# A change to a kernel

A Trainium2 kernel in raw Bass. Each change is traced through the code before it is run; then its result is given, and at the end why.

## The inputs

From the reference program:

~~~python
kernel_name = 'mk_xattn_ffn_d1_seqx_r4_953d0d'
~~~

The reference program's inputs, by name, type and shape:

~~~text
x: float32 [16, 256, 256]
fside_BxSxS_0: float32 [16, 256, 256]
ctx_1024: float32 [16, 256, 256]
L0_xattn_Wq: float32 [256, 256]
L0_xattn_bq: float32 [256]
L0_xattn_Wk: float32 [256, 256]
L0_xattn_bk: float32 [256]
L0_xattn_Wv: float32 [256, 256]
L0_xattn_bv: float32 [256]
L0_xattn_Wp: float32 [256, 256]
L0_xattn_bp: float32 [256]
L0_ffn_w_router: float32 [256, 8]
L0_ffn_w_gating: float32 [256, 8]
L0_ffn_w_gate: float32 [8, 256, 1024]
L0_ffn_w_up: float32 [8, 256, 1024]
L0_ffn_w_down: float32 [8, 1024, 256]
~~~

## The kernel

This version passes the check below. Parts that the changes do not touch are left out, as marked.

~~~python
from contextlib import ExitStack
import concourse.bass as bass
from concourse import mybir
ALU = mybir.AluOpType
ACT = mybir.ActivationFunctionType
AX = mybir.AxisListType
F32 = mybir.dt.float32
F32R = mybir.dt.float32r
# ... lines 9 to 15 stand in the diff
def kernel_body(nc, x, ctx1, ctx2, Wq, bq, Wk, bk, Wv, bv, Wp, bp, w_router, w_gating,
                              w_gate, w_up, w_down, out):
    B, N, D = x.shape
    E, _, F = w_gate.shape
    HD = 16
    H = D // HD
    QT = N // P
    KC = 4
    NK = KC * P
# ... lines 25 to 35 stand in the diff
    DVE_LOW = (1, 3, 5, 7)
    SCALE = float(HD) ** -0.5
    T = B * N
    assert (N, D, H, B) == (256, 256, 16, 16) and F == 1024 and E == 8
# ... lines 40 to 42 left out
    FC = 2
    UF = FC * P
    UPE = F // UF
    EXPERT = F // P
    GROUP = E * EXPERT
    FSTEPS = GROUPS * GROUP
    UNITS = FSTEPS // FC
    ADDS = (E - 1) * DC
    FTURNS = FSTEPS // STEPS
    START = GB * STEPS + 19
# ... lines 53 to 58 stand in the diff
    x_v, c1_v, c2_v = rows(x), rows(ctx1), rows(ctx2)
    out_v = out.rearrange("b (t p) d -> p (b t) d", p=P)
    x1_v = d_x1.rearrange("(t p) d -> p t d", p=P)
    with ExitStack() as ctx:
        def sem(name):
            return ctx.enter_context(nc.semaphore(name))
        def sb(name, shape, dt=F32):
            return ctx.enter_context(nc.sbuf_tensor(name, shape, dt))
        def pb(name, shape, dt=F32):
            return ctx.enter_context(nc.psum_tensor(name, shape, dt))
        with ExitStack() as early:
            def raw(name, shape, dt=F32):
                return early.enter_context(nc.sbuf_tensor(name, shape, dt))
            wraw = raw("wraw", [P, 4, DC, D])
            rraw = raw("rraw", [P, DC, 2 * E])
        Pt = [sb(f"Pt{i}", [P, 2 * N]) for i in range(RING)]
# ... lines 75 to 88 stand in the diff
        ve = sb("ve", [P, QT])
        rstd = sb("rstd", [P, QT])
        XN = sb("XN", [P, QT, D])
        X2 = sb("X2", [P, QT, D])
        C1 = sb("C1", [P, QT, D])
# ... lines 94 to 105 stand in the diff
        VS = sb("VS", [P, KC, H, VW], BF16)
        vres = sb("vres", [P, KC, 4 * HD])
        negmax = sb("negmax", [P, 2, 4])
        avs = sb("avs", [P, OCT, HD])
        rsum = sb("rsum", [P, OCT])
        ATT = sb("ATT", [P, QT, D])
        X1 = sb("X1", [P, QT, D])
# ... lines 113 to 127 left out
        cwT = sb("cwT", [E, N])
# ... lines 129 to 132 left out
        ps_m = pb("ps_m", [P, 512])
        ps_g, ps_u = ps_s[1], ps_t[1]
        stage_w = sb("stage_w", [P, 3, 2, UF])
        W = [dict(g=(sb(f"wg_hi{n}", [P, DC, UF], F32R), sb(f"wg_lo{n}", [P, DC, UF], F32R)),
# ... lines 137 to 147 left out
        class Count:
            def __init__(self, name, per):
                self.sem, self.per = sem(name), per
# ... lines 151 to 156 left out
        d_ps = sem("d_ps"); wout_done = sem("wout_done"); acc_done = sem("acc_done")
# ... lines 158 to 163 stand in the diff
        xr_in = Count("xr_in", 16); xb_done = Count("xb_done", 1)
        x1_out = Count("x1_out", 16); cw_out = Count("cw_out", 16)
        st_done = Count("st_done", 2); mv_done = Count("mv_done", 5); ve_done = Count("ve_done", 1)
# ... lines 167 to 178 stand in the diff
        t_ps = Count("t_ps", 32); exp_done = Count("exp_done", 32)
        lo_dve = Count("lo_dve", STEPS // OCT * len(DVE_LOW)); lo_pool = Count("lo_pool", STEPS - lo_dve.per)
        av_ps = Count("av_ps", 32)
        avs_done = Count("avs_done", 4); rsum_done = Count("rsum_done", 4); att_done = Count("att_done", 4)
# ... lines 183 to 186 left out
        x2T_ps = Count("x2T_ps", 1); x2T_h = Count("x2T_h", 1); x2T_l = Count("x2T_l", 1)
        lg_ps = Count("lg_ps", 1); lgs_done = Count("lgs_done", 1); lmax_done = Count("lmax_done", 1); ldif_done = Count("ldif_done", 1)
        lexp_done = Count("lexp_done", 2); lsum_done = Count("lsum_done", 1)
# ... lines 190 to 202 stand in the diff
                if (self.b + d) * count.per + nth > 0:
                    eng.wait_ge(count.sem, (self.b + d) * count.per + nth)
            def at(self, d):
# ... lines 206 to 209 left out
        def wait_for(eng, counter, nth):
            if nth > 0:
                eng.wait_ge(counter, nth)
# ... lines 213 to 237 stand in the diff
            if b == -1:
                present = [(FIRST_AT[name][k] if name in FIRST_AT else s, name, k, d) for s, name, k, d in present]
# ... lines 240 to 256 left out
        def score_bank(j):
            return ps_s[0] if j - AHEAD >= START else ps_s[j % 2]
# ... lines 259 to 290 left out
        def by_dve(i):
# ... lines 292 to 304 stand in the diff
        block = ctx.enter_context(nc.Block())
        @block.sync
# ... lines 307 to 313 stand in the diff
                        load_bias(2)
                    if n == 3:
                        eng.dma_start(VF[:, QT:KC, :], one(c2_v, Turn(-1), 1)).then_inc(c2_in.sem, 16)
# ... lines 317 to 319 left out
                eng.dma_start(rraw[:, :, 0:E], w_router.rearrange("(c p) n -> p c n", p=P)).then_inc(w_in[4], 16)
# ... lines 321 to 326 stand in the diff
                for step in range(STEPS):
# ... lines 328 to 347 left out
                    if step == 24 and turn.has(-1):
                        turn.wait(eng, cwT_done, -1, 1)
                        eng.dma_start(d_cw[:, bass.ds((turn.b - 1) * N, N)], cwT[:]).then_inc(cw_out.sem, 16)
                    f = turn.f(step)
# ... lines 352 to 357 stand in the diff
                        batch = turn.closed * GB + (step - 24) // 2
                        eng.wait_ge(y_done, batch + 1)
                        eng.dma_start(out_v[:, bass.ds(batch * QT, QT), :],
                                      yt[batch % GB][:].rearrange("p (t n) -> p t n", n=D)).then_inc(y_out[batch % GB], 16)
# ... lines 362 to 403 left out
        def _(pe):
# ... lines 405 to 407 left out
            def project(ps, col, width, a, t, w):
                n, last = 0, 3 * DC - 1
                for act, wt in passes(a, w):
                    for c in range(DC):
                        mm = pe.matmul(ps[:, col:col + width], act[:, c, t * P:(t + 1) * P], wt[:, c, :],
                                       start=(n == 0), stop=(n == last))
                        n += 1
                return mm
# ... lines 416 to 422 left out
            def transpose_in(ps, src):
                for c in range(DC):
                    for t in range(QT):
# ... lines 426 to 433 stand in the diff
                if name == "xT":
                    turn.wait(pe, xn_done, 1, QT)
                    transpose_in(ps, XN).then_inc(xT_ps.sem, 1)
                elif name == "cT":
                    turn.wait(pe, c1_in, 1, 16)
                    if turn.b == -1:
                        pe.wait_ge(ident_done, 2)
                    transpose_in(ps, C1).then_inc(cT_ps.sem, 1)
                elif name == "q":
                    turn.wait(pe, xT_h, 1, 1)
# ... lines 444 to 484 stand in the diff
                elif name == "o":
                    turn.wait(pe, aT_h, -1, 1)
                    turn.wait(pe, aT_l, -1, 1)
                    if turn.b == 1:
                        pe.wait_ge(w_low, 5)
                    for t in range(QT):
                        mm = project(ps, t * D, D, (zT_hi, zT_lo), t, (wp_hi, wp_lo))
                    mm.then_inc(o_ps.sem, 1)
                elif name == "y":
                    g = turn.closed
                    pe.wait_ge(acc_done, ADDS * (g + 1))
                    for t in range(QT):
                        for c in range(DC):
                            mm = pe.transpose(ps[:, t * D + c * P:t * D + (c + 1) * P], acc[:, c, k, t * P:(t + 1) * P], ident[:])
# ... lines 499 to 563 left out
            def body(turn):
                for step in range(STEPS):
# ... lines 566 to 575 left out
                    for i in range(first, first + 4) if turn.has(d) and first % 4 == 0 else ():
# ... lines 577 to 586 left out
                        for kc in range(KC):
                            slot = (i // 4 * KC + kc) % RING
                            col = (h % 2) * N + qt * P
                            hi = Pt[slot][:].bitcast(BF16)
                            pe.matmul(a, hi[:, 2 * col + 1:2 * (col + P):2], VS[:, kc, h, :],
                                      start=(kc == 0), stop=False)
                            mm = pe.matmul(a, Pt_lo[slot][:, col:col + P], VS[:, kc, h, :],
                                           start=False, stop=(kc == KC - 1))
                        mm.then_inc(av_ps.sem, 1)
                    name, k, d, one, freed = misc(turn, step)
                    if name:
                        do_misc(turn, name, k, d, one, freed)
# ... lines 599 to 610 stand in the diff
                        pair, kc = i // KC, i % KC
                        if kc == 0:
                            turn.wait(pe, qm_done, 0, 2 * pair + 2)
# ... lines 614 to 620 stand in the diff
        def _(act):
# ... lines 622 to 629 left out
            def weights_high(n, unit):
                act.wait_ge(fw_in[n], 16 * (unit + 1))
                counter, per = ((g_ps, FC), (u_ps, FC), (d_ps, DC * FC))[n]
# ... lines 633 to 643 left out
                high_of(0)
# ... lines 645 to 659 stand in the diff
                    if f == 0:
# ... lines 661 to 667 left out
                    if (turn.b, step) in EARLY_WEIGHTS:
# ... lines 669 to 691 stand in the diff
                        if step == at + 2 and turn.has(d):
                            turn.wait(act, v_r, d, o + 1)
                            act.activation(v_part(o, 1), v_rest(), ACT.Copy).then_inc(v_2.sem, 1)
                    if step == 18 and turn.has(-1):
# ... lines 696 to 698 left out
                        for g, scale in enumerate((1.0, GATE_SCALE)):
                            act.activation(lexp[:, :, g, :], ldif[:, :, g, :], ACT.Exp,
                                           scale=scale).then_inc(lexp_done.sem, 1)
                    name, k, d, one, _ = misc(turn, step)
                    ps = bank(one) if name else None
# ... lines 704 to 710 stand in the diff
                        turn.wait(act, used[0], d - 1, used[1])
                        if name == "x2T":
                            wait_for(act, u_ps, GROUP * ((turn.b - 1) // GB - 1))
                        if name == "aT" and turn.has(0):
                            turn.wait(act, q_ps, 0, 1)
# ... lines 716 to 741 stand in the diff
                        act.activation(cwT[:], ps[0:E, 0:N], ACT.Copy).then_inc(cwT_done.sem, 1)
                    if turn.has(0):
                        i = step
                        turn.wait(act, t_ps, 0, i + 1)
# ... lines 746 to 751 left out
        def _(dve):
            parts = [(wkv_hi[:, :, 0:D], wkv_lo[:, :, 0:D], wraw[:, 0]), (wkv_hi[:, :, D:2 * D], wkv_lo[:, :, D:2 * D], wraw[:, 1]),
                     (wq_hi[:], wq_lo[:], wraw[:, 2]), (wp_hi[:], wp_lo[:], wraw[:, 3]), (wr[:, :, 0, :], wr[:, :, 1, :], rraw[:])]
# ... lines 755 to 761 stand in the diff
                                         op0=ALU.add, op1=ALU.mult).then_inc(gate_done, 1)
# ... lines 763 to 769 left out
            def weigh_output(f, c):
# ... lines 771 to 775 left out
                if e == 0:
                    wait_for(dve, y_ps, GB * g)
                    part = acc[:, c].rearrange("p k n -> p (k n)")
# ... lines 779 to 834 left out
            def body(turn):
                for step in range(STEPS):
# ... lines 837 to 839 left out
                    if f is not None and f + 1 < FSTEPS:
                        gate_of(f + 1)
# ... lines 842 to 850 stand in the diff
                        norm_stats(turn, 2, 23, step, X, x_in, st, mv, ve, st_done, mv_done, ve_done, rstd_done)
                    d, i = item_at(step, 1 - BEHIND)
                    if turn.has(d) and i % OCT == OCT - 1:
# ... lines 854 to 879 left out
                    ps = bank(one) if name else None
# ... lines 881 to 887 stand in the diff
                        turn.wait(dve, used[0], d - 1, used[1])
                        dve.tensor_tensor(lo[:], ps[:].rearrange("p (c n) -> p c n", n=N), hi[:].bitcast(F32),
                                          ALU.subtract).then_inc(lo_c.sem, 1)
                    if name == "y":
# ... lines 892 to 914 stand in the diff
                        dve.tensor_tensor(X1[:], ps[:].rearrange("p (t n) -> p t n", n=D), X1[:],
                                          ALU.add).then_inc(x1_done.sem, 1)
# ... lines 917 to 920 left out
                    if name == "lg":
                        parts = ps[:, 0:QT * 4 * E].rearrange("p (t s e) -> p t s e", t=QT, s=2)
                        lg = lgs[:].rearrange("p t (g e) -> p t g e", g=2)
# ... lines 924 to 944 left out
                    if turn.has(d) and by_dve(i):
                        turn.wait(dve, exp_done, d, i + 1)
                        slot = i % RING
# ... lines 948 to 951 left out
        def _(pool):
            pool.memset(ident[:], 0.0).then_inc(ident_done, 1)
            pool.wait_ge(ident_done, 1)
            pool.affine_select(out=ident[:], in_=ident[:], compare_op=ALU.not_equal, fill=1.0, base=0,
# ... lines 956 to 964 stand in the diff
            def take_off(turn, d, o, s, src, part_done, res, res_done):
                turn.wait(pool, part_done, d, o + 1)
                pool.tensor_tensor(res, src, v_part(o, s), ALU.subtract).then_inc(res_done.sem, 1)
            def weights_low(n, unit):
                hi, lo = W[unit % 2]["gud"[n]]
# ... lines 970 to 987 left out
            def body(turn):
                for step in range(STEPS):
                    d, i = item_at(step, AHEAD - 1)
                    if turn.has(d) and i % 4 == 3:
# ... lines 992 to 1005 left out
                        pool.tensor_tensor(rest, nm, cols[:, :, :, 2 * HD], ALU.subtract).then_inc(mq_m.sem, 1)
                        turn.wait(pool, mq_m, d, 2 * pair + 2)
                        pool.tensor_tensor(cols[:, :, :, 2 * HD + 2], rest, cols[:, :, :, 2 * HD + 1],
                                           ALU.subtract).then_inc(mq_l.sem, 1)
# ... lines 1010 to 1016 stand in the diff
                        turn.wait(pool, x2_done, -2, QT)
# ... lines 1018 to 1023 left out
                    if turn.has(d) and not by_dve(i):
                        turn.wait(pool, exp_done, d, i + 1)
                        slot = i % RING
                        pool.tensor_tensor(Pt_lo[slot][:], Pt[slot][:], Pt[slot][:].bitcast(BF16)[:, 1::2],
                                           ALU.subtract).then_inc(lo_pool.sem, 1)
                    for o, at, d in v_at(turn):
                        if step == at and turn.has(d):
                            turn.wait(pool, v_3, d, o)
# ... lines 1032 to 1052 stand in the diff
                    if f is not None:
                        weights_ahead(f)
# ... lines 1055 to 1079 left out
~~~

## The check

Each version is built for the chip and then run in the instruction-level simulator with its race detector on. The run must end, and the outputs must be finite and agree with the reference within bounds. A version can fail by a data race, a semaphore race, a deadlock, NaN or inf, wrong values, a read of memory that it has not written, or a refusal by the build. The simulator fills memory that was never written with NaN and refuses most reads of bytes that still belong to an earlier tile.

## Change 1, to the kernel above

~~~diff
--- before.py
+++ after.py
@@ -9,7 +9,7 @@
 F16 = mybir.dt.float16
 BF16 = mybir.dt.bfloat16
 P = 128
-SLOTS = 4
+ROWS = 32
 LN_EPS = 1e-5
 CW_EPS = 1e-9
 GATE_SCALE = 10.0
@@ -25,11 +25,12 @@
     DC = D // P
     STEPS = H * QT
     AHEAD = 8
-    QRING = 4
     BEHIND = 5
     RING = 8
     PAIRS = H // 2
-    HS = SLOTS * HD
+    HS = 2 * ROWS
+    TOP = 3 * ROWS
+    GP = PAIRS // 2
     VW = 3 * HD + 1
     OCT = 8
     NOCT = STEPS // OCT
@@ -53,6 +54,8 @@
     CLOSED = START // STEPS + GB
     assert FTURNS == GB * GROUPS
     d_x1 = nc.dram_tensor("d_x1", [T, D], F32, kind="Internal").ap()
+    d_k = nc.dram_tensor("d_k", [B, 2, D, NK], F32, kind="Internal").ap()
+    d_q = nc.dram_tensor("d_q", [B, 2, D, N], F32, kind="Internal").ap()
     d_cw = nc.dram_tensor("d_cw", [E, T], F32, kind="Internal").ap()
     def rows(a):
         return a.rearrange("b (t p) d -> b p t d", p=P)
@@ -75,14 +78,14 @@
         Pt_lo = [sb(f"Pt_lo{i}", [P, 2 * N], F16) for i in range(RING)]
         ident = sb("ident", [P, P])
         zeros = sb("zeros", [P, 4, 16])
-        ident_r = sb("ident_r", [P, P], F32R)
         ident_b = sb("ident_b", [P, P], BF16)
         neg_half = sb("neg_half", [P, QT])
         wq_hi, wq_lo = sb("wq_hi", [P, DC, D], F32R), sb("wq_lo", [P, DC, D], F32R)
         wkv_hi, wkv_lo = sb("wkv_hi", [P, DC, 2 * D], F32R), sb("wkv_lo", [P, DC, 2 * D], F32R)
         wp_hi, wp_lo = sb("wp_hi", [P, DC, D], F32R), sb("wp_lo", [P, DC, D], F32R)
         wr = sb("wr", [P, DC, 2, 2 * E], F32R)
-        bias = sb("bias", [P, 4, D])
+        bias = sb("bias", [P, 2, D])
+        bT = sb("bT", [P, 2, DC])
         X = sb("X", [P, QT, D])
         st = sb("st", [P, QT, 6])
         mv = sb("mv", [P, QT, 6])
@@ -94,12 +97,11 @@
         xT_hi, xT_lo = sb("xT_hi", [P, DC, N], F32R), sb("xT_lo", [P, DC, N], F32R)
         zT_hi, zT_lo = xT_hi, xT_lo
         cT_hi, cT_lo = sb("cT_hi", [P, DC, N], F32R), sb("cT_lo", [P, DC, N], F32R)
-        QF = sb("QF", [P, QT, D])
-        KVM = sb("KVM", [P, QT + KC, D])
-        KF, VF = KVM[:, 0:QT, :], KVM[:, QT:QT + KC, :]
-        qstack = sb("qstack", [P, QT * H, SLOTS, HD], F32R)
-        kstack = sb("kstack", [P, KC * H, SLOTS, HD], F32R)
-        QTs = sb("QTs", [P, QRING, 2, N], F32R)
+        VF = sb("VF", [P, KC, D])
+        qT_hi, qT_lo = sb("qT_hi", [P, DC, N], F32R), sb("qT_lo", [P, DC, N], F32R)
+        kT_hi, kT_lo = sb("kT_hi", [P, DC, NK], F32R), sb("kT_lo", [P, DC, NK], F32R)
+        QTs = sb("QTs", [P, PAIRS, 2, N], F32R)
+        key_rows = sb("key_rows", [P, NK])
         mq = [sb(f"mq{i}", [P, QT, P], BF16) for i in range(2)]
         mrest = sb("mrest", [P, 4])
         KTs = sb("KTs", [P, PAIRS, NK], F32R)
@@ -158,6 +160,7 @@
         y_ps = sem("y_ps"); y_done = sem("y_done")
         x1t_in = [sem(f"x1t_in{k}") for k in range(GB)]; y_out = [sem(f"y_out{k}") for k in range(GB)]
         w_in = [sem(f"w_in{n}") for n in range(5)]; b_in = [sem(f"b_in{m}") for m in range(4)]; b_scaled = sem("b_scaled")
+        rows_in = sem("rows_in"); rows_clear = sem("rows_clear")
         ident_done = sem("ident_done"); const_ready = sem("const_ready")
         w_high = sem("w_high"); w_low = sem("w_low")
         x_in = Count("x_in", 16); c1_in = Count("c1_in", 16); c2_in = Count("c2_in", 16)
@@ -167,12 +170,13 @@
         rstd_done = Count("rstd_done", 1); xn_done = Count("xn_done", 2)
         xT_ps = Count("xT_ps", 1); xT_h = Count("xT_h", 1); xT_l = Count("xT_l", 1)
         cT_ps = Count("cT_ps", 1); cT_h = Count("cT_h", 1); cT_l = Count("cT_l", 1)
-        q_ps = Count("q_ps", 1); q_done = Count("q_done", 1)
-        kv_ps = Count("kv_ps", 2); kv_done = Count("kv_done", 2)
-        qs_h = Count("qs_h", 1); qs_l = Count("qs_l", 1)
-        ks_h = Count("ks_h", 1); ks_l = Count("ks_l", 1); ms_h = Count("ms_h", 1); ms_l = Count("ms_l", 1)
-        qT_ps = Count("qT_ps", 8); qT_done = Count("qT_done", 16)
-        kT_ps = Count("kT_ps", 8); kT_done = Count("kT_done", 8)
+        q_ps = Count("q_ps", 1); q_h = Count("q_h", 2); q_l = Count("q_l", 2)
+        k_ps = Count("k_ps", 1); k_h = Count("k_h", 2); k_l = Count("k_l", 2)
+        k_out = Count("k_out", 32); q_out = Count("q_out", 32)
+        m_ps = Count("m_ps", 1); m_h = Count("m_h", 1); m_l = Count("m_l", 1)
+        v_ps = Count("v_ps", 1); v_done = Count("v_done", 1)
+        k_in = [Count(f"k_in{g}", 16 * 3) for g in range(2)]
+        q_in = [Count(f"q_in{g}", 16 * 7) for g in range(2)]
         v_1 = Count("v_1", 4); v_r = Count("v_r", 4); v_2 = Count("v_2", 4); v_3 = Count("v_3", 4)
         s_ps = Count("s_ps", 32); max_done = Count("max_done", 32)
         mq_h = Count("mq_h", 8); mq_m = Count("mq_m", 16); mq_l = Count("mq_l", 8); qm_ps = Count("qm_ps", 8); qm_done = Count("qm_done", 16)
@@ -190,13 +194,12 @@
         cprod_done = Count("cprod_done", 1); csum_done = Count("csum_done", 2)
         cden_done = Count("cden_done", 1); crec_done = Count("crec_done", 1); cw_done = Count("cw_done", 1)
         cwT_ps = Count("cwT_ps", 1); cwT_done = Count("cwT_done", 1)
-        CONSTS = 9
+        CONSTS = 7
         LAST = (START + FSTEPS) // STEPS
         class Turn:
             def __init__(self, b):
                 self.b = b
                 self.closed = (b - CLOSED) // GB if b >= CLOSED and (b - CLOSED) % GB == 0 else None
-                self.qs_at, self.ks_at, self.ms_at = (10, 8, 5) if b == -1 else (18, 12, 13)
             def has(self, d):
                 return 0 <= self.b + d < B
             def wait(self, eng, count, d, nth):
@@ -213,25 +216,18 @@
         def turns(body):
             for b in range(-2, LAST + 1):
                 body(Turn(b))
-        ITEMS = [(0, "kT", 5, 0), (1, "kT", 6, 0), (2, "qq", 1, 0), (3, "cT", 0, 1), (4, "kT", 7, 0), (5, "aT", 0, -1),
-                 (6, "qq", 2, 0), (8, "o", 0, -1), (9, "kv", 0, 1), (10, "qq", 3, 0), (11, "kv", 1, 1), (13, "xT", 0, 1),
-                 (14, "qq", 4, 0), (15, "x2T", 0, -1), (16, "q", 0, 1), (17, "lg", 0, -1), (18, "qq", 5, 0), (19, "kT", 0, 1),
-                 (20, "kT", 1, 1), (21, "y", 0, 0), (22, "qq", 6, 0), (23, "cwT", 0, -1), (24, "y", 1, 0), (25, "kT", 2, 1),
-                 (26, "qq", 7, 0), (27, "kT", 3, 1), (28, "kT", 4, 1), (30, "qq", 0, 1)]
-        FIRST_AT = {"cT": (1,), "xT": (2,), "kv": (4, 6), "q": (9,)}
-        def q_ahead(k, d):
-            return (k + 2) % PAIRS, d + (k + 2) // PAIRS
+        ITEMS = [(1, "cT", 0, 1), (2, "qm", 1, 0), (4, "k", 0, 1), (5, "aT", 0, -1), (6, "qm", 2, 0), (8, "o", 0, -1),
+                 (9, "v", 0, 1), (10, "qm", 3, 0), (11, "xT", 0, 1), (12, "m", 0, 1), (13, "q", 0, 1), (14, "qm", 4, 0),
+                 (15, "x2T", 0, -1), (17, "lg", 0, -1), (18, "qm", 5, 0), (21, "y", 0, 0), (22, "qm", 6, 0),
+                 (23, "cwT", 0, -1), (24, "y", 1, 0), (26, "qm", 7, 0), (30, "qm", 0, 1)]
+        FIRST_AT = {"cT": (1,), "xT": (2,), "k": (4,), "m": (6,), "q": (7,), "v": (9,)}
         def released(b, name, k, d):
             turn = Turn(b)
             if name == "y":
                 return [] if turn.closed is None else [(y_done, turn.closed * GB + k + 1)]
-            if name == "qq":
-                ahead, da = q_ahead(k, d)
-                freed = [(d, qm_done, 2 * k + 2), (da, qT_done, 2 * ahead + 2)]
-                return [(count.sem, (b + at) * count.per + nth) for at, count, nth in freed if turn.has(at)]
-            count, nth = {"kT": (kT_done, k + 1), "kv": (kv_done, k + 1), "xT": (xT_l, 1), "cT": (cT_l, 1), "aT": (aT_l, 1),
-                          "x2T": (x2T_l, 1), "q": (q_done, 1), "o": (x1_done, 1), "lg": (ldif_done, 1),
-                          "cwT": (cwT_done, 1)}[name]
+            count, nth = {"qm": (qm_done, 2 * k + 2), "k": (k_l, 2), "m": (m_l, 1), "v": (v_done, 1), "xT": (xT_l, 1),
+                          "cT": (cT_l, 1), "aT": (aT_l, 1), "x2T": (x2T_l, 1), "q": (q_l, 2), "o": (x1_done, 1),
+                          "lg": (ldif_done, 1), "cwT": (cwT_done, 1)}[name]
             return [(count.sem, (b + d) * count.per + nth)] if turn.has(d) else []
         def items_of(b):
             present = [(s, name, k, d) for s, name, k, d in ITEMS if released(b, name, k, d)]
@@ -292,13 +288,6 @@
             return i % OCT in DVE_LOW
         def low_parts(i, dve):
             return sum(by_dve(j) == dve for j in range(i))
-        def slots(stack, t, a, b, step):
-            return stack[:, t * H:(t + QT) * H, a:b:step, :]
-        def heads_twice(flat):
-            v = flat.rearrange("p t (h d) -> p (t h) d", d=HD)
-            return v.unsqueeze(2).broadcast_to([P, QT * H, 2, HD])
-        def heads(flat):
-            return flat.rearrange("p t (h d) -> p (t h) d", d=HD)
         def raw_weights(n):
             w = stage_w[:, n]
             return w.rearrange("p c (k n) -> p (c k) n", n=D) if n == 2 else w
@@ -307,7 +296,12 @@
         def _(eng):
             def first_loads():
                 def load_bias(m):
-                    eng.dma_start(bias[:, m], (bq, bk, bv, bp)[m].rearrange("(o n) -> o n", o=1).broadcast_to([P, D])).then_inc(b_in[m], 16)
+                    if m < 2:
+                        for c in range(DC):
+                            eng.dma_start(bT[:, m, c:c + 1], (bq, bk)[m][bass.ds(c * P, P)].rearrange("(p o) -> p o", o=1)).then_inc(b_in[m], 16)
+                    else:
+                        eng.dma_start(bias[:, m - 2], (bv, bp)[m - 2].rearrange("(o n) -> o n", o=1)
+                                      .broadcast_to([P, D])).then_inc(b_in[m], 16)
                 for n, w in enumerate((Wk, Wv, Wq, Wp)):
                     if n == 2:
                         load_bias(1)
@@ -321,6 +315,35 @@
                 eng.dma_start(rraw[:, :, E:2 * E], w_gating.rearrange("(c p) n -> p c n", p=P)).then_inc(w_in[4], 16)
                 for n in range(3):
                     load_weights(n, 0)
+                eng.wait_ge(const_ready, CONSTS)
+                eng.dma_start(KTs[TOP:P].bitcast(F32), key_rows[TOP:P].unsqueeze(1).broadcast_to([ROWS, PAIRS, NK])).then_inc(rows_in, 16)
+            def store_keys(turn, d):
+                turn.wait(eng, k_l, d, 2)
+                turn.wait(eng, m_l, d, 1)
+                for n, part in enumerate((kT_hi, kT_lo)):
+                    eng.dma_start(d_k[turn.b + d, n].rearrange("(c p) n -> p c n", p=P), part[:].bitcast(F32)).then_inc(k_out.sem, 16)
+            def store_queries(turn, d):
+                turn.wait(eng, q_l, d, 2)
+                for n, part in enumerate((qT_hi, qT_lo)):
+                    eng.dma_start(d_q[turn.b + d, n].rearrange("(c p) n -> p c n", p=P), part[:].bitcast(F32)).then_inc(q_out.sem, 16)
+            def place_keys(turn, d, g):
+                turn.wait(eng, k_out, d, 32)
+                turn.wait(eng, t_ps, d - 1, 2 * OCT * (g + 1))
+                for slot, part in enumerate((0, 1, 0)):
+                    eng.dma_start(KTs[slot * ROWS:(slot + 1) * ROWS, g * GP:(g + 1) * GP, :].bitcast(F32),
+                                  d_k[turn.b + d, part, bass.ds(g * P, P)].rearrange("(a r) n -> r a n", r=ROWS)).then_inc(k_in[g].sem, 16)
+            def place_queries(turn, d, g):
+                turn.wait(eng, q_out, d, 32)
+                turn.wait(eng, t_ps, d - 1, 2 * OCT * (g + 1))
+                if turn.b == -1:
+                    eng.wait_ge(const_ready, CONSTS)
+                pairs = slice(g * GP, (g + 1) * GP)
+                for slot, part in enumerate((0, 0, 1)):
+                    src = d_q[turn.b + d, part, bass.ds(g * P, P)].rearrange("(a h r) n -> h r a n", h=2, r=HD)
+                    for h in range(2):
+                        r = slot * ROWS + h * HD
+                        eng.dma_start(QTs[r:r + HD, pairs, h, :].bitcast(F32), src[h]).then_inc(q_in[g].sem, 16)
+                eng.dma_start(QTs[TOP:TOP + 3, pairs].bitcast(F32), QTs[TOP + 3:TOP + 6, pairs].bitcast(F32)).then_inc(q_in[g].sem, 16)
             def one(v, turn, d):
                 return v[turn.at(d)].rearrange("o p t d -> p (o t) d")
             def body(turn):
@@ -352,6 +375,19 @@
                     if f is not None:
                         weights_ahead(f)
                         combine_ahead(f)
+                    first = turn.b == -1
+                    if turn.has(1) and step == (10 if first else 14):
+                        store_keys(turn, 1)
+                    if turn.has(1) and step == (10 if first else 15):
+                        store_queries(turn, 1)
+                    if turn.has(1) and step == (11 if first else 17):
+                        place_keys(turn, 1, 0)
+                    if turn.has(1) and step == (11 if first else 19):
+                        place_queries(turn, 1, 0)
+                    if turn.has(0) and step == 1:
+                        place_keys(turn, 0, 1)
+                    if turn.has(0) and step == 3:
+                        place_queries(turn, 0, 1)
                     if step in (10, 12) and turn.closed is not None:
                         load_residual(turn.closed, (step - 10) // 2)
                     if step in (24, 26) and turn.closed is not None:
@@ -426,8 +462,16 @@
                         mm = pe.transpose(ps[:, c * N + t * P:c * N + (t + 1) * P],
                                           src[:, t, c * P:(c + 1) * P], ident[:])
                 return mm
-            def stack_block(stack, t, pair):
-                return stack[:, t * H + 2 * pair:t * H + 2 * pair + 2].rearrange("p h s d -> p (h s d)")
+            def project_across(ps, col, a, w):
+                (act, act_lo), (wt, wt_lo) = a, w
+                for m in range(DC):
+                    n, last = 0, 3 * DC - 1
+                    for tok, half in ((act, wt), (act, wt_lo), (act_lo, wt)):
+                        for c in range(DC):
+                            mm = pe.matmul(ps[:, m * N:(m + 1) * N], half[:, c, col + m * P:col + (m + 1) * P], tok[:, c, :],
+                                           start=(n == 0), stop=(n == last))
+                            n += 1
+                return mm
             def do_misc(turn, name, k, d, one, freed):
                 ps = bank(one)
                 wait_all(pe, freed)
@@ -444,41 +488,31 @@
                     turn.wait(pe, xT_l, 1, 1)
                     if turn.b == -1:
                         pe.wait_ge(w_low, 3)
-                    for t in range(QT):
-                        mm = project(ps, t * D, D, (xT_hi, xT_lo), t, (wq_hi, wq_lo))
-                    mm.then_inc(q_ps.sem, 1)
-                elif name == "kv":
+                    project_across(ps, 0, (xT_hi, xT_lo), (wq_hi, wq_lo)).then_inc(q_ps.sem, 1)
+                elif name == "k":
+                    turn.wait(pe, cT_h, 1, 1)
+                    turn.wait(pe, cT_l, 1, 1)
+                    if turn.b == -1:
+                        pe.wait_ge(w_low, 1)
+                    project_across(ps, 0, (cT_hi, cT_lo), (wkv_hi, wkv_lo)).then_inc(k_ps.sem, 1)
+                elif name == "m":
+                    turn.wait(pe, c2_in, 1, 16)
+                    transpose_in(ps, VF[:, QT:KC, :]).then_inc(m_ps.sem, 1)
+                elif name == "v":
                     turn.wait(pe, cT_h, 1, 1)
                     turn.wait(pe, cT_l, 1, 1)
                     if turn.b == -1:
                         pe.wait_ge(w_low, 2)
-                    project(ps, 0, 2 * D, (cT_hi, cT_lo), k, (wkv_hi, wkv_lo)).then_inc(kv_ps.sem, 1)
-                elif name == "kT":
+                    for t in range(QT):
+                        mm = project(ps, t * D, D, (cT_hi, cT_lo), t, (wkv_hi[:, :, D:2 * D], wkv_lo[:, :, D:2 * D]))
+                    mm.then_inc(v_ps.sem, 1)
+                elif name == "qm":
                     if turn.b == -1:
-                        pe.wait_ge(ident_done, 4)
-                        pe.wait_ge(const_ready, CONSTS)
-                    if k == 0:
-                        for count in (ks_h, ks_l, ms_h, ms_l):
-                            turn.wait(pe, count, 1, 1)
-                    for t in range(KC):
-                        mm = pe.transpose(ps[:, t * P:(t + 1) * P].bitcast(F32R), stack_block(kstack, t, k),
-                                          ident_r[:])
-                    mm.then_inc(kT_ps.sem, 1)
-                elif name == "qq":
-                    if turn.has(d):
-                        turn.wait(pe, mq_l, d, k + 1)
-                        for t in range(QT):
-                            mm = pe.matmul(ps[:, t * P:(t + 1) * P], mq[k % 2][:, t, :], ident_b[:], start=True, stop=True)
-                        mm.then_inc(qm_ps.sem, 1)
-                    pair, da = q_ahead(k, d)
-                    if turn.has(da):
-                        if pair == 0:
-                            turn.wait(pe, qs_h, da, 1)
-                            turn.wait(pe, qs_l, da, 1)
-                        for t in range(QT):
-                            mm = pe.transpose(ps[:, N + t * P:N + (t + 1) * P].bitcast(F32R),
-                                              stack_block(qstack, t, pair), ident_r[:])
-                        mm.then_inc(qT_ps.sem, 1)
+                        pe.wait_ge(ident_done, 3)
+                    turn.wait(pe, mq_l, d, k + 1)
+                    for t in range(QT):
+                        mm = pe.matmul(ps[:, t * P:(t + 1) * P], mq[k % 2][:, t, :], ident_b[:], start=True, stop=True)
+                    mm.then_inc(qm_ps.sem, 1)
                 elif name == "aT":
                     turn.wait(pe, att_done, -1, NOCT)
                     transpose_in(ps, ATT).then_inc(aT_ps.sem, 1)
@@ -599,12 +633,15 @@
                     d, i = item_at(step, AHEAD)
                     if turn.has(d):
                         h, qt = i // QT, i % QT
-                        if i % 4 == 0:
-                            turn.wait(pe, kT_done, d, h // 2 + 1)
-                            turn.wait(pe, qT_done, d, 2 * (h // 2) + 2)
+                        if i % (4 * GP) == 0:
+                            g = i // (4 * GP)
+                            if turn.b + d == 0:
+                                pe.wait_ge(rows_in, 16)
+                            turn.wait(pe, k_in[g], d, k_in[g].per)
+                            turn.wait(pe, q_in[g], d, q_in[g].per)
                         j = (turn.b + d) * STEPS + i
                         wait_scores_read(pe, j)
-                        pe.matmul(score_bank(j)[:], QTs[:, h // 2 % QRING, h % 2, qt * P:(qt + 1) * P],
+                        pe.matmul(score_bank(j)[:], QTs[:, h // 2, h % 2, qt * P:(qt + 1) * P],
                                   KTs[:, h // 2, :], start=True, stop=True).then_inc(s_ps.sem, 1)
                     if turn.has(0):
                         i = step
@@ -614,7 +651,7 @@
                         j = turn.b * STEPS + i
                         wait_keys_read(pe, j)
                         pe.matmul(key_bank(j)[:], KTs[:, pair, kc * P:(kc + 1) * P],
-                                  QTs[:, pair % QRING].rearrange("p h n -> p (h n)"),
+                                  QTs[:, pair].rearrange("p h n -> p (h n)"),
                                   start=True, stop=True).then_inc(t_ps.sem, 1)
             turns(body)
         @block.scalar
@@ -645,15 +682,11 @@
             parts = [(wkv_hi[:, :, 0:D], wraw[:, 0]), (wkv_hi[:, :, D:2 * D], wraw[:, 1]), (wq_hi[:], wraw[:, 2]),
                      (wp_hi[:], wraw[:, 3]), (wr[:, :, 0, :], rraw[:])]
             act.wait_ge(ident_done, 2)
-            act.activation(ident_r[:], ident[:], ACT.Copy).then_inc(ident_done, 1)
             act.activation(ident_b[:], ident[:], ACT.Copy).then_inc(ident_done, 1)
-            act.wait_ge(const_ready, 2)
-            act.activation(QTs[:].rearrange("p r h n -> p (r h n)"), zeros[:, 0, 0:1].broadcast_to([P, QRING * 2 * N]),
-                           ACT.Copy).then_inc(const_ready, 1)
             def split_high(n):
                 hi, raw = parts[n]
                 act.wait_ge(w_in[n], 32 if n == 4 else 16)
-                act.activation(hi, raw, ACT.Copy).then_inc(w_high, 1)
+                act.activation(hi, raw, ACT.Copy, scale=SCALE if n == 2 else 1.0).then_inc(w_high, 1)
             def body(turn):
                 for step in range(STEPS):
                     f = turn.f(step)
@@ -669,23 +702,10 @@
                         weights_high(*EARLY_WEIGHTS[turn.b, step])
                     for n in HIGH_AT.get((turn.b, step), ()):
                         split_high(n)
-                    if step == turn.qs_at and turn.has(1):
-                        turn.wait(act, q_done, 1, 1)
-                        turn.wait(act, qT_ps, 0, PAIRS)
-                        act.activation(slots(qstack, 0, 0, 2, 1), heads_twice(QF[:]), ACT.Copy).then_inc(qs_h.sem, 1)
-                    if step == turn.ks_at and turn.has(1):
-                        turn.wait(act, kv_done, 1, QT)
-                        turn.wait(act, kT_ps, 0, PAIRS)
-                        act.activation(slots(kstack, 0, 0, 4, 3), heads_twice(KF), ACT.Copy).then_inc(ks_h.sem, 1)
-                    if step == turn.ms_at and turn.has(1):
-                        turn.wait(act, c2_in, 1, 16)
-                        turn.wait(act, kT_ps, 0, PAIRS)
-                        act.activation(slots(kstack, QT, 0, 4, 3), heads_twice(VF[:, QT:KC, :]),
-                                       ACT.Copy).then_inc(ms_h.sem, 1)
                     for o, at, d in v_at(turn):
                         if step == at and turn.has(d):
                             if o == 0:
-                                turn.wait(act, kv_done, d, QT)
+                                turn.wait(act, v_done, d, 1)
                                 turn.wait(act, c2_in, d, 16)
                             turn.wait(act, av_ps, d - 1, OCT * (o + 1))
                             act.activation(v_part(o, 0), v_source(o), ACT.Copy).then_inc(v_1.sem, 1)
@@ -704,7 +724,7 @@
                     if name in ("xT", "cT", "aT", "x2T"):
                         d, full, hi, out_c, used = {
                             "xT": (1, xT_ps, xT_hi, xT_h, (q_ps, 1)),
-                            "cT": (1, cT_ps, cT_hi, cT_h, (kv_ps, QT)),
+                            "cT": (1, cT_ps, cT_hi, cT_h, (v_ps, 1)),
                             "aT": (-1, aT_ps, zT_hi, aT_h, (o_ps, 1)),
                             "x2T": (-1, x2T_ps, tokens(turn.b - 1)[0], x2T_h, (lg_ps, 1))}[name]
                         turn.wait(act, full, d, 1)
@@ -716,26 +736,24 @@
                         if name == "xT" and turn.has(-1):
                             turn.wait(act, o_ps, -1, 1)
                         act.activation(hi[:], ps[:].rearrange("p (c n) -> p c n", n=N), ACT.Copy).then_inc(out_c.sem, 1)
-                    if name == "kT":
-                        turn.wait(act, kT_ps, d, k + 1)
-                        turn.wait(act, t_ps, d - 1, 4 * k + 4)
-                        act.activation(KTs[:, k, :], ps[:], ACT.Copy).then_inc(kT_done.sem, 1)
-                    if name == "qq":
-                        pair, da = q_ahead(k, d)
+                    if name in ("k", "q"):
+                        full, hi, out_c, b_at, used = {"k": (k_ps, kT_hi, k_h, 1, k_out), "q": (q_ps, qT_hi, q_h, 0, q_out)}[name]
                         if turn.b == -1:
-                            act.wait_ge(const_ready, CONSTS)
-                        if turn.has(da):
-                            turn.wait(act, qT_ps, da, pair + 1)
-                        if turn.has(d):
-                            turn.wait(act, qm_ps, d, k + 1)
-                            for h in range(2):
-                                top = slice(HS * h + 2 * HD, HS * h + 2 * HD + 3)
-                                act.activation(QTs[top, k % QRING, h, :], ps[top, 0:N], ACT.Copy).then_inc(qm_done.sem, 1)
-                        if turn.has(da):
-                            turn.wait(act, t_ps, da, KC * (pair - QRING + 1))
-                            for h in range(2):
-                                r = slice(HS * h, HS * h + HS)
-                                act.activation(QTs[r, pair % QRING, h, :], ps[r, N:2 * N], ACT.Copy).then_inc(qT_done.sem, 1)
+                            act.wait_ge(*((b_in[1], 32) if name == "k" else (b_scaled, 1)))
+                        turn.wait(act, full, 1, 1)
+                        turn.wait(act, used, 0, 32)
+                        for m in range(DC):
+                            act.activation(hi[:, m, 0:N], ps[:, m * N:(m + 1) * N], ACT.Identity,
+                                           bias=bT[:, b_at, m:m + 1]).then_inc(out_c.sem, 1)
+                    if name == "m":
+                        turn.wait(act, m_ps, 1, 1)
+                        turn.wait(act, k_out, 0, 32)
+                        act.activation(kT_hi[:, :, N:NK], ps[:].rearrange("p (c n) -> p c n", n=N), ACT.Copy).then_inc(m_h.sem, 1)
+                    if name == "qm":
+                        turn.wait(act, qm_ps, d, k + 1)
+                        for h in range(2):
+                            act.activation(QTs[TOP:TOP + 3, k, h, :], ps[HS * h + ROWS:HS * h + ROWS + 3, 0:N],
+                                           ACT.Copy).then_inc(qm_done.sem, 1)
                     if name == "cwT":
                         turn.wait(act, cwT_ps, -1, 1)
                         turn.wait(act, cw_out, -2, 16)
@@ -755,7 +773,8 @@
             def split_low(n):
                 hi, lo, raw = parts[n]
                 dve.wait_ge(w_high, n + 1)
-                dve.tensor_tensor(lo, raw, hi.bitcast(F32), ALU.subtract).then_inc(w_low, 1)
+                dve.scalar_tensor_tensor(out=lo, in0=raw, scalar=SCALE if n == 2 else 1.0, in1=hi.bitcast(F32),
+                                         op0=ALU.mult, op1=ALU.subtract).then_inc(w_low, 1)
             def gate_of(f):
                 dve.wait_ge(tanh_done, f + 1)
                 dve.scalar_tensor_tensor(out=hf[:], in0=hf[:], scalar=1.0, in1=ps_g[:],
@@ -842,9 +861,12 @@
                         hidden_of(f + 1)
                     for n in LOW_AT.get((turn.b, step), ()):
                         split_low(n)
-                    if turn.b == -1 and step == 8:
-                        dve.wait_ge(b_in[0], 16)
-                        dve.tensor_scalar(bias[:, 0], bias[:, 0], SCALE, None, ALU.mult).then_inc(b_scaled, 1)
+                    if turn.b == -2 and step == 0:
+                        dve.wait_ge(rows_clear, 1)
+                        dve.memset(key_rows[TOP:TOP + 3, :], 1.0).then_inc(const_ready, 1)
+                    if turn.b == -1 and step == 4:
+                        dve.wait_ge(b_in[0], 32)
+                        dve.tensor_scalar(bT[:, 0], bT[:, 0], SCALE, None, ALU.mult).then_inc(b_scaled, 1)
                     if turn.has(-1):
                         norm_stats(turn, -1, 9, step, X1, x1_done, st2, mv2, ve2, st2_done, mv2_done, ve2_done, rstd2_done)
                     if turn.has(2):
@@ -881,7 +903,7 @@
                     if name in ("xT", "cT", "aT", "x2T"):
                         d, hi, lo, hi_c, lo_c, used = {
                             "xT": (1, xT_hi, xT_lo, xT_h, xT_l, (q_ps, 1)),
-                            "cT": (1, cT_hi, cT_lo, cT_h, cT_l, (kv_ps, QT)),
+                            "cT": (1, cT_hi, cT_lo, cT_h, cT_l, (v_ps, 1)),
                             "aT": (-1, zT_hi, zT_lo, aT_h, aT_l, (o_ps, 1)),
                             "x2T": (-1, *tokens(turn.b - 1), x2T_h, x2T_l, (lg_ps, 1))}[name]
                         turn.wait(dve, hi_c, d, 1)
@@ -892,23 +914,29 @@
                         dve.wait_ge(y_ps, turn.closed * GB + k + 1)
                         dve.wait_ge(x1t_in[k], 16 * (turn.closed + 1))
                         dve.tensor_tensor(yt[k][:], ps[:], yt[k][:], ALU.add).then_inc(y_done, 1)
-                    if name == "kv":
-                        turn.wait(dve, kv_ps, 1, k + 1)
-                        if k == 0:
-                            turn.wait(dve, ks_l, 0, 1)
-                            turn.wait(dve, v_3, 0, NOCT)
-                            if turn.b == -1:
-                                dve.wait_ge(b_in[1], 16)
-                                dve.wait_ge(b_in[2], 16)
-                        dve.tensor_tensor(KVM[:, k:k + QT + 1:QT, :], ps[:].rearrange("p (s n) -> p s n", n=D), bias[:, 1:3, :],
-                                          ALU.add).then_inc(kv_done.sem, 1)
-                    if name == "q":
-                        turn.wait(dve, q_ps, 1, 1)
-                        turn.wait(dve, qs_l, 0, 1)
-                        dve.wait_ge(b_scaled, 1)
-                        dve.scalar_tensor_tensor(out=QF[:], in0=ps[:].rearrange("p (t n) -> p t n", n=D), scalar=SCALE,
-                                                 in1=bias[:, 0:1, :].broadcast_to([P, QT, D]),
-                                                 op0=ALU.mult, op1=ALU.add).then_inc(q_done.sem, 1)
+                    if name in ("k", "q"):
+                        hi, lo, hi_c, lo_c, b_at, used = {"k": (kT_hi, kT_lo, k_h, k_l, 1, k_out),
+                                                          "q": (qT_hi, qT_lo, q_h, q_l, 0, q_out)}[name]
+                        if turn.b == -1:
+                            dve.wait_ge(*((b_in[1], 32) if name == "k" else (b_scaled, 1)))
+                        turn.wait(dve, used, 0, 32)
+                        for m in range(DC):
+                            turn.wait(dve, hi_c, 1, m + 1)
+                            dve.scalar_tensor_tensor(out=lo[:, m, 0:N], in0=ps[:, m * N:(m + 1) * N], scalar=bT[:, b_at, m:m + 1],
+                                                     in1=hi[:, m, 0:N].bitcast(F32), op0=ALU.add,
+                                                     op1=ALU.subtract).then_inc(lo_c.sem, 1)
+                    if name == "m":
+                        turn.wait(dve, m_h, 1, 1)
+                        turn.wait(dve, k_out, 0, 32)
+                        dve.tensor_tensor(kT_lo[:, :, N:NK], ps[:].rearrange("p (c n) -> p c n", n=N),
+                                          kT_hi[:, :, N:NK].bitcast(F32), ALU.subtract).then_inc(m_l.sem, 1)
+                    if name == "v":
+                        turn.wait(dve, v_ps, 1, 1)
+                        turn.wait(dve, v_3, 0, NOCT)
+                        if turn.b == -1:
+                            dve.wait_ge(b_in[2], 16)
+                        dve.tensor_tensor(VF[:, 0:QT, :], ps[:].rearrange("p (t n) -> p t n", n=D),
+                                          bias[:, 0:1, :].broadcast_to([P, QT, D]), ALU.add).then_inc(v_done.sem, 1)
                     if name == "o":
                         turn.wait(dve, o_ps, -1, 1)
                         turn.wait(dve, xb_done, -1, 1)
@@ -956,9 +984,8 @@
                                pattern=[[-1, P]], channel_multiplier=1).then_inc(ident_done, 1)
             pool.memset(neg_half[:], -0.5).then_inc(const_ready, 1)
             pool.memset(zeros[:], 0.0).then_inc(const_ready, 1)
-            pool.memset(kstack[:, :, 2, 3:HD].bitcast(F32), 0.0).then_inc(const_ready, 1)
-            pool.memset(kstack[:, :, 2, 0:3].bitcast(F32), 1.0).then_inc(const_ready, 1)
-            pool.memset(qstack[:, :, 2, :].bitcast(F32), 0.0).then_inc(const_ready, 1)
+            pool.memset(key_rows[:], 0.0).then_inc(rows_clear, 1)
+            pool.memset(QTs[:].bitcast(F32), 0.0).then_inc(const_ready, 1)
             pool.memset(VS[:, :, :, 3 * HD:VW], 1.0).then_inc(const_ready, 1)
             for m in mq:
                 pool.memset(m[:], 0.0).then_inc(const_ready, 1)
@@ -1010,7 +1037,7 @@
                     if step == 4 and turn.has(-1):
                         turn.wait(pool, xr_in, -1, 16)
                         pool.wait_ge(b_in[3], 16)
-                        pool.tensor_tensor(X1[:], X1[:], bias[:, 3:4, :].broadcast_to([P, QT, D]),
+                        pool.tensor_tensor(X1[:], X1[:], bias[:, 1:2, :].broadcast_to([P, QT, D]),
                                            ALU.add).then_inc(xb_done.sem, 1)
                     if step == 12 and turn.has(-1):
                         turn.wait(pool, ve2_done, -1, 1)
@@ -1032,21 +1059,6 @@
                             take_off(turn, d, o, 0, v_source(o), v_1, v_rest(), v_r)
                         if step == at + 2 and turn.has(d):
                             take_off(turn, d, o, 1, v_rest(), v_2, v_part(o, 2), v_3)
-                    if step == turn.qs_at and turn.has(1):
-                        turn.wait(pool, qs_h, 1, 1)
-                        pool.tensor_tensor(slots(qstack, 0, 3, 4, 1)[:, :, 0, :], heads(QF[:]),
-                                           slots(qstack, 0, 0, 1, 1)[:, :, 0, :].bitcast(F32),
-                                           ALU.subtract).then_inc(qs_l.sem, 1)
-                    if step == turn.ks_at and turn.has(1):
-                        turn.wait(pool, ks_h, 1, 1)
-                        pool.tensor_tensor(slots(kstack, 0, 1, 2, 1)[:, :, 0, :], heads(KF),
-                                           slots(kstack, 0, 0, 1, 1)[:, :, 0, :].bitcast(F32),
-                                           ALU.subtract).then_inc(ks_l.sem, 1)
-                    if step == turn.ms_at and turn.has(1):
-                        turn.wait(pool, ms_h, 1, 1)
-                        pool.tensor_tensor(slots(kstack, QT, 1, 2, 1)[:, :, 0, :], heads(VF[:, QT:KC, :]),
-                                           slots(kstack, QT, 0, 1, 1)[:, :, 0, :].bitcast(F32),
-                                           ALU.subtract).then_inc(ms_l.sem, 1)
                     f = turn.f(step)
                     if (turn.b, step) in EARLY_WEIGHTS:
                         weights_low(*EARLY_WEIGHTS[turn.b, step])
~~~

### Trace

1. Hunks in order.
   - Constants: `ROWS = 32`, `HS = 64`, `TOP = 96`, `GP = 4`; `QRING` is dropped.
   - New DRAM tensors `d_k`, `d_q`.
   - SBUF: `ident_r`, `QF`, `KVM`, `qstack`, `kstack` go. `VF`, `qT_*`, `kT_*`, `key_rows`, `bT` come. `QTs` grows to 8 pairs and `bias` shrinks to 2.
   - Semaphores: `rows_in`, `rows_clear`, `k_*`, `q_*`, `m_*`, `v_*`, `k_in`, `q_in`; `CONSTS` 9 to 7.
   - `ITEMS`, `FIRST_AT`, `released` are rewritten.
   - Sync gets store and place DMAs. PE gets `project_across` and the items k, m, v, qm. ACT and DVE get matching splits; the stack copies are removed.

2. Space. Removed per partition: 8 KiB qstack, 16 KiB kstack, 2 KiB QF, 2 KiB of KVM, 0.5 KiB ident_r, 2 KiB bias. Added: 8 KiB QTs, 4 KiB qT, 8 KiB kT, 2 KiB key_rows, a few bytes of bT. The result is about 8.5 KiB smaller.

3. `const_ready`. Pool gives neg_half, zeros, QTs, VS and two mq, making 6; DVE's `memset(key_rows[TOP:TOP + 3, :], 1.0)` makes 7, equal to `CONSTS`. DVE waits `rows_clear`, incremented after Pool's first two memsets, so its increment cannot replace those. `ident_done` is 2 from Pool plus one `ident_b`, and PE waits 3. Both counts agree.

4. Do first loads deadlock? Sync waits `const_ready` 7 after issuing its loads. DVE supplies its increment at turn -2, step 0, needing only Pool's opening memset. Sync then fills `KTs[96:128]` and increments `rows_in`. PE waits `rows_in` 16 before batch 0's first score. This also carries the constant ordering for QTs, VS and mq that the removed PE wait gave. The first qm is at step 30, after the score at step 24.

5. Data layout. For g = 1, `d_q[..., 128:256]` splits as a=4, h=2, r=16; destination `QTs[r:r+16, 4:8, h, :]` is [16, 4, 256], matching `src[h]`. KTs takes [32, 4, 512] from `(a r) n`. Query slots are hi, hi, lo and key slots hi, lo, hi: the products are hi·hi, hi·lo, lo·hi. The other head's 16 rows stay at Pool's zero. In every DMA here the partition dimension is dim 0, as the Trainium skill's SBUF page demands.

6. The max rows. Scores need `QTs[96:99]` zero, yet the previous batch left its maxima there. The seventh query DMA copies rows 99:102, never written after the memset, over 96:99. Its count is 6 + 1 = 7 DMAs, 112, equal to `16 * 7`. ACT later writes 96:99 after `qm_ps`, behind `mq_l`, the maxima, the scores and `q_in`. Its input starts at partition 32 or 96, where `cols[..., 2 * HD]` puts the maxima. With rows 96:99 of the keys at 1.0 the sums are right.

7. Reuse of KTs and QTs. Placing group 0 waits `t_ps` 16 of the previous batch: pairs 0 to 3 times four chunks, the last issued at step 15. Group 1 waits 32 in the next turn at steps 1 and 3; its first score is i = 16, step 8. For batch 0 the `t_ps` thresholds are at most 0. For batch 15 group 1 is still placed, through `has(0)`. Each wait takes the full total of its DMAs, as the Trainium skill's DMA page requires, and next-batch increments sit behind PE reads. This closes through `turn.wait(eng, t_ps, d - 1, 2 * OCT * (g + 1))`.

8. DRAM trip. `store_keys` waits `k_l` 2 and `m_l` 1 and increments 32; `place_keys` waits 32 before reading. Both key writers, ACT and DVE, wait `k_out` of the old batch before rewriting kT. Queries are the same with `q_out`. Slices are per batch, so nothing is reused.

9. Values. Wq hi is raw·0.25 and lo is `raw * SCALE - hi`; the bias is scaled once, `b_in[0]` 32 for two column loads. `kT_lo` is `(ps + b) - hi`. In `project_across`, weights are stationary and tokens move, output [channel, token]: `half[:, c, m*P:(m+1)*P]` against `tok[:, c, :]`, 6 matmuls per m. The second m's start clears written-bits of the bank, but group m = 0 is already finished, so nothing accumulates there afterwards.

10. VF. `m` transposes the c2 half after `c2_in`. The next load's wait is left out. `v_3` of the same batch follows ACT's `v_1`, and ACT's m copy at step 12 waits `m_ps`, so the last `v_3` implies the transpose is finished. DVE's write of the other half waits `v_3` of the old batch.

11. cT reuse now waits `v_ps`. k at step 4 precedes v at step 9 on PE in every turn, and matmuls complete in order, so it covers both reads. xT at step 11 waits `o_ps` from step 8. Both close.

12. First-turn order. q moves from 9 to 7 and waits `w_low` 3; DVE at step 7 waits for `q_h`. If `LOW_AT` gave Wq at step 8 or later this would be a cycle. Likewise ACT's first `v_1` now depends on v at step 9 instead of the second kv at step 6. `LOW_AT` and `v_at` are in left-out lines. Steady-state `v_1` needs av item 7, about step 10, so a late place is plausible. DVE's b_scaled moves to step 4, before q, which fits a deliberate shift. XN had to be ready by step 2 of this turn already.

13. PSUM in k and q. ACT reads columns 0:256, increments `k_h`, then reads 256:512. DVE waits only `m + 1`, so its m = 0 read may overlap ACT's m = 1 read in the same bank, at disjoint columns. The Trainium skill's PSUM page counts even read against read as a collision on silicon. Nothing printed orders the pair. The bytes are disjoint and both accesses are reads, so there is no data dependency; whether the detector reports this cannot be settled from the printed lines. It remains the main suspicion. Bank release is sound: `k_l` 2 follows both `k_h`.

14. Weighing. Counts, layouts, slot reuse and numerics close. The riskiest new access is the DMA zeroing of `QTs[96:99]`, closed by the `t_ps` wait in `place_queries`. Residual risks are the read/read bank overlap of step 13, first, and the unseen first-turn schedule of step 12. The forecast is a pass, with moderate confidence.

Verdict before the run: it passes the check (chance of passing: 64 in 100).

### Result

The version failed with a data race.

~~~text
PsumBankConflict: PSUM bank conflict (core 0): DVE READ(ps_m) and the earlier Activation READ(ps_m) both use PSUM bank 7, partitions 0-31, and nothing orders them: the earlier instruction is Activation instruction #8 and engine DVE is only synchronized with Activation instructions through #7.
Prior Instruction I-23379 : ACT Activation out=[dt.float32r@kT_hi_set+512:[[1024, 128], [1, 256]]] in=[dt.float32@ps_m_set+256:[[512, 128], [1, 256]], dt.float32@bT_set+3:[[4, 128], [1, 1]], 1, 0] func=ActivationFunctionType.Identity  update:S[k_h]++1
Current Instruction I-31502 : DVE TensorScalarPtr wait:S[k_h]>=1 out=[dt.float32r@kT_lo_set:[[1024, 128], [1, 256]]] in=[dt.float32@ps_m_set:[[512, 128], [1, 256]], dt.float32@bT_set+2:[[4, 128], [1, 1]], dt.float32@kT_hi_set:[[1024, 128], [1, 256]]] op0=AluOpType.add reverse0=False op1=AluOpType.subtract reverse1=False apply_transpose=False is_tensor_scalar_addr=False is_scalar_tensor_tensor=True is_tensor_tensor_scan=False negate_second_output=False  update:S[k_l]++1
~~~

## Trying a fix

Step 13 found this fault. The DVE instruction reads `ps_m` column 0 on `k_h` >= 1, which orders it behind Activation #7 only. Activation #8, reading from column 256 of bank 7, is the m = 1 half. The shared branch gives q the same gap.

~~~diff
--- before.py
+++ after.py
@@ -922,5 +922,5 @@
                         turn.wait(dve, used, 0, 32)
                         for m in range(DC):
-                            turn.wait(dve, hi_c, 1, m + 1)
+                            turn.wait(dve, hi_c, 1, DC)
                             dve.scalar_tensor_tensor(out=lo[:, m, 0:N], in0=ps[:, m * N:(m + 1) * N], scalar=bT[:, b_at, m:m + 1],
                                                      in1=hi[:, m, 0:N].bitcast(F32), op0=ALU.add,
~~~

`DC` is 2, the full count that `k_h` and `q_h` gain per batch, so both ACT reads end before DVE's first read of the bank. ACT needs no `k_l` or `q_l` between its two halves, so no cycle arises. The next batch's increments wait for `k_out` or `q_out`, behind the low parts. Any further fault among the rewritten DMA, qm and VF orderings may have been hidden, but those closed in the trace, so a pass is likely. Chance of passing: 82 in 100.

The patched version passed the check.

The pass confirms that waiting for both ACT increments orders the two engines' reads, and that no second fault lay behind this one in the check; the patched version was not run on a chip. It cures the fault for k and q in their shared line. It gives up the overlap of DVE's first half with ACT's second. With `DC` inside the loop, the second wait repeats the first and adds no order.

## Why change 1 failed

The rule is in the Trainium skill's PSUM page: accesses by two engines to one bank and quadrant need an order, even when both only read and their columns are disjoint. Before the change the q and kv results were read from PSUM by DVE alone, and the kT result by ACT alone, so no such pair arose inside these items.

On a chip, overlapping reads would do harm: that page reports `PSUM_COLLISION` and wrong data for a ScalarE read against a VectorE read.

The trace in hindsight. Step 13 had the pair and the page's rule, then weakened both: "The bytes are disjoint and both accesses are reads, so there is no data dependency". It left open whether the detector judges by bytes. The rule goes by bank and quadrant, and the printed `m + 1` against `range(DC)`, with both slices in one 512-column bank, left the pair unordered whenever k or q runs. Step 14 then ranked it as a residual risk and forecast a pass.

Step 10's conclusion about the last `v_3` holds, but its argument leaves out a link: it does not show that ACT's last `v_1` follows the transpose. For batch 0, `v_1` waits for `v_done`, and PE issues v at step 9 after m at step 6. For a later batch, ACT's last `v_1` waits for all 32 `av_ps` of the batch before. The last of these needs the last `exp_done`, and so the `t_ps` matmul that PE issues at step 31, after m at step 12. The first-turn order questioned in step 12 rests on left-out lines; the patched version keeps it and passes, so it is no deadlock. The recounts in steps 2, 3 and 6 (8.5 KiB, 7, 112) hold.

To carry over. When a per-half counter lets a second engine start on one half of a PSUM bank, check whether a later instruction of the first engine can still access that bank and quadrant at the same time. Disjoint columns and two reads do not excuse the overlap.
